# A change to a kernel

A Trainium2 kernel in raw Bass. Each change is traced through the code before it is run; then its result is given, and at the end why.

## The inputs

The reference program's inputs, by name, type and shape:

~~~text
x: float32 [32, 56, 256]
ctx_1024: float32 [32, 1500, 128]
mask_BxS2_bf1: bool [32, 1500]
L0_attn_Wq: float32 [256, 256]
L0_attn_bq: float32 [256]
L0_attn_Wk: float32 [256, 256]
L0_attn_bk: float32 [256]
L0_attn_Wv: float32 [256, 256]
L0_attn_bv: float32 [256]
L0_attn_Wo: float32 [256, 256]
L0_attn_bo: float32 [256]
L0_xattn_Wq: float32 [256, 2048]
L0_xattn_Wk: float32 [128, 1024]
L0_xattn_Wv: float32 [128, 1024]
L0_xattn_Wo: float32 [2048, 256]
L0_ffn_router_weight: float32 [8, 256]
L0_ffn_gate_up_proj: float32 [8, 352, 256]
L0_ffn_down_proj: float32 [8, 256, 176]
L0_ffn_sh_gate_w: float32 [704, 256]
L0_ffn_sh_up_w: float32 [704, 256]
L0_ffn_sh_down_w: float32 [256, 704]
L0_ffn_shared_gate_w: float32 [1, 256]
~~~

## The kernel

This version passes the check below. Parts that the changes do not touch are left out, as marked.

~~~python
from contextlib import ExitStack
import numpy as np
import concourse.bass as bass
from concourse import mybir
ALU = mybir.AluOpType
ACT = mybir.ActivationFunctionType
AX = mybir.AxisListType
F32 = mybir.dt.float32
F32R = mybir.dt.float32r
BF16 = mybir.dt.bfloat16
U8 = mybir.dt.uint8
B, S, F = 32, 56, 256
KC = F // 128
PAIR = 2 * S
NPAIR = B // 2
TILES = 4
BLK = TILES * PAIR
NBLK = NPAIR // TILES
# ... lines 19 to 31 left out
EXPERTS, I_MOE, I_SH = 8, 176, 704
NR = EXPERTS + 1
IW = EXPERTS * I_MOE + I_SH
IC = -(-IW // 128)
# ... lines 36 to 38 left out
    for semaphore, count in waits[:-1]:
        engine.wait_ge(semaphore, count)
    semaphore, count = waits[-1]
# ... lines 42 to 54 left out
def phase_a(nc, D, A_hi, A_lo, M_fold):
    with ExitStack() as ctx:
        def sb(name, shape, dt=F32):
            return ctx.enter_context(nc.sbuf_tensor(name, shape, dt))
        def sem(name):
            return ctx.enter_context(nc.semaphore("a_" + name))
        bank = [ctx.enter_context(nc.psum_tensor(f"a_bank{j}", [128, 512], F32)) for j in range(8)]
# ... lines 62 to 69 left out
        ident = sb("a_ident", [128, 128])
# ... lines 71 to 92 left out
        fold_loaded, loaded, x_loaded = sem("fold_loaded"), sem("loaded"), sem("x_loaded")
        folded, fold_taken, fold_rest = sem("folded"), sem("fold_taken"), sem("fold_rest")
        y_turned, yT_hi_done, yT_lo_done, yT_stored = sem("y_turned"), sem("yT_hi_done"), sem("yT_lo_done"), sem("yT_stored")
        half_set = sem("half_set")
# ... lines 97 to 103 left out
        p_done, z_done = sem("p_done"), sem("z_done")
# ... lines 105 to 121 left out
            def block_io(i, first=False):
                if not first:
                    sp.wait_ge(v_done, 2 * i)
                    sp.wait_ge(xb_done, i)
                sp.dma_start(xT[:], D["xT"][:, :, bass.ts(i, BLK)]).then_inc(x_loaded, 16)
                sp.dma_start(x[:], D["x"][:, bass.ts(i, TILES), :]).then_inc(x_loaded, 16)
                for t in range(TILES):
                    sp.wait_ge(y_done, TILES * i + t + 1)
                    sp.dma_start(D["y1"][:, bass.ds(i * TILES + t, 1), :], y[:, t:t + 1]).then_inc(y_stored, 16)
                sp.wait_ge(yT_lo_done, TILES * (i + 1))
                sp.dma_start(D["y1T_hi"][:, bass.ts(i, TILES)], yT_hi[:].bitcast(F32)).then_inc(yT_stored, 16)
                sp.dma_start(D["y1T_lo"][:, bass.ts(i, TILES)], yT_lo[:].bitcast(F32)).then_inc(yT_stored, 16)
# ... lines 134 to 139 left out
        def _(pe):
# ... lines 141 to 157 left out
            def block_pe(i, first=False):
# ... lines 159 to 185 left out
                for t in range(TILES):
                    pe.wait_ge(e_normed, TILES * i + t + 1)
                    for h in range(SA_HEADS):
                        mm = pe.transpose(bank[4 + t][0:PAIR, h * PAIR:(h + 1) * PAIR], e[:, t, h, :],
                                          ident[0:PAIR, 0:PAIR])
                    mm.then_inc(eT_done, 1)
                for t in range(TILES):
                    pe.wait_ge(eT_taken, TILES * i + t + 1)
                    for m in range(KC):
                        mm = pe.matmul(bank[t][:, m * 2 * PAIR:(m + 1) * 2 * PAIR], v[:, t, m * 128:(m + 1) * 128],
                                       eT[:, t, m * 2 * PAIR:(m + 1) * 2 * PAIR], start=True, stop=True)
                    mm.then_inc(o_done, 1)
                for t in range(TILES):
                    pe.wait_ge(o_taken, 2 * (TILES * i + t + 1))
                    for m in range(KC):
                        mm = pe.matmul(bank[4 + t][0:PAIR, 0:F], oT[:, t, m, :], saw[:, 3, m, :],
                                       start=(m == 0), stop=(m == KC - 1))
                    mm.then_inc(p_done, 1)
                for t in range(TILES):
                    pe.wait_ge(y_done, TILES * i + t + 1)
                    for kc in range(KC):
                        mm = pe.transpose(bank[4 + t][:, kc * PAIR:(kc + 1) * PAIR], y[:, t, kc * 128:(kc + 1) * 128],
# ... lines 208 to 213 left out
        def _(act):
# ... lines 215 to 219 left out
            def block_act(i, first=False):
                for m in range(KC):
                    act.wait_ge(qk_done, 4 * i + m + 1)
                    act.activation(qT[:, m, :], bank[m][:, 0:BLK], ACT.Identity,
                                   bias=bqk[:, 0, m:m + 1]).then_inc(qk_taken, 1)
                for m in range(KC):
                    act.wait_ge(qk_done, 4 * i + KC + m + 1)
                    for k in range(2):
                        own = slice(SA_D * k, SA_D * (k + 1))
                        act.activation(kT[own, k, m, :], bank[KC + m][own, 0:BLK], ACT.Identity,
                                       bias=bqk[own, 1, m:m + 1]).then_inc(qk_taken, 1)
                for t in range(TILES):
                    act.wait_ge(shift_done, TILES * i + t + 1)
                    for h in range(SA_HEADS):
                        act.activation(e[:, t, h, :], bank[t][0:PAIR, h * PAIR:(h + 1) * PAIR], ACT.Exp,
                                       bias=shift[:, t, h:h + 1], scale=float(SA_SCALE),
                                       accum_out=den[:, t, h:h + 1]).then_inc(e_done, 1)
                for t in range(TILES):
                    act.wait_ge(eT_done, TILES * i + t + 1)
                    act.copy(eT[:, t, :], bank[4 + t][0:PAIR, 0:SA_HEADS * PAIR]).then_inc(eT_taken, 1)
                for t in range(TILES):
                    act.wait_ge(y_turned, TILES * i + t + 1)
                    if not first:
                        act.wait_ge(yT_stored, 32 * i)
                    act.copy(yT_hi[:, t].rearrange("p k q -> p (k q)"), bank[4 + t][:, 0:KC * PAIR]).then_inc(yT_hi_done, 1)
# ... lines 245 to 248 left out
        def _(dve):
# ... lines 250 to 258 left out
            def block_dve(i, first=False):
# ... lines 260 to 306 left out
        def _(pool):
            pool.wait_ge(loaded, 16 * 11)
            pool.wait_ge(half_set, 1)
            def block_pool(i, first=False):
                pool.wait_ge(x_loaded, 32 * (i + 1))
                if not first:
                    pool.wait_ge(z_done, TILES * i)
                pool.tensor_tensor(xb[:], x[:], bo[:].unsqueeze(1).to_broadcast([PAIR, TILES, F]),
                                   ALU.add).then_inc(xb_done, 1)
                for t in range(TILES):
                    pool.wait_ge(var_done, TILES * i + t + 1)
                    pool.tensor_tensor(mv[:, t, 1:2], mv[:, t, 1:2], half[:], ALU.pow).then_inc(rstd_done, 1)
# ... lines 319 to 321 left out
def phase_b(nc, D, A_hi, A_lo, M_fold):
    with ExitStack() as ctx:
        def sb(name, shape, dt=F32):
            return ctx.enter_context(nc.sbuf_tensor("b_" + name, shape, dt))
        def sem(name):
            return ctx.enter_context(nc.semaphore("b_" + name))
        def ps(name):
            return ctx.enter_context(nc.psum_tensor("b_" + name, [128, 512], F32))
# ... lines 330 to 332 left out
        misc_bank = ps("misc")
        ident = sb("ident", [128, 128])
        ones_r = sb("ones_r", [2 * UNITS[0], 128], F32R)
        own_unit = [sb(f"own_unit{k}", [2 * UNITS[k], UNITS[k], 128]) for k in range(2)]
# ... lines 337 to 365 left out
        y2 = sb("y2", [PAIR, F])
# ... lines 367 to 370 left out
        res_loaded, y2_stored = sem("res_loaded"), sem("y2_stored")
# ... lines 372 to 379 left out
        z_done, stat_chain, var_done, rstd_done, y2_done = sem("z_done"), sem("stat_chain"), sem("var_done"), sem("rstd_done"), sem("y2_done")
# ... lines 381 to 463 left out
        def _(pe):
            pe.wait_ge(const_loaded, 16 * CONSTS)
            pe.wait_ge(const_set, 3)
            def queries(i, g, first):
# ... lines 468 to 473 left out
                for k in range(4):
                    out = score_bank[g % FILLS][:, k * PAIR:(k + 1) * PAIR]
                    terms = [(A, y, kc) for kc in range(KC) for A, y in ((A_hi, y1T_hi), (A_hi, y1T_lo), (A_lo, y1T_hi))]
                    for n, (A, y, kc) in enumerate(terms):
                        mm = pe.matmul(out, A[:, 4 * g + k, kc * 128:(kc + 1) * 128], y[:, kc, :],
                                       start=(n == 0), stop=(n == len(terms) - 1))
                mm.then_inc(q_done, 1)
            def fill(i, slot, m):
# ... lines 482 to 492 left out
                hi = q_hi[:, b].rearrange("p h q -> p (h q)")[:, r0:r0 + 128]
                lo = q_lo[:, b].rearrange("p h q -> p (h q)")[:, r0:r0 + 128]
# ... lines 495 to 497 left out
            def turn(i, n, first):
# ... lines 499 to 503 left out
                for u in range(units(slot)):
                    mm = pe.transpose(turn_bank[n % 3][0:CK, u * 128:(u + 1) * 128],
                                      p[slot % 2][:, u, c * CK:(c + 1) * CK], ident[:])
                mm.then_inc(turned, 1)
            def weigh(i, n, first):
# ... lines 509 to 516 left out
                hi, lo = c_hi[:, b, c * CD:(c + 1) * CD], c_lo[:, b, c * CD:(c + 1) * CD]
# ... lines 518 to 534 left out
            def project(i):
                pe.wait_ge(oT_done, OT_OPS * SLOTS * (i + 1))
                for h in range(XH):
                    mm = pe.matmul(misc_bank[0:PAIR, 0:F], oT[:, h].rearrange("p b q -> p (b q)"), M_fold[:, h, :],
# ... lines 539 to 561 left out
        def _(act):
# ... lines 563 to 571 left out
            def exps(i, slot, u):
# ... lines 573 to 601 left out
        def _(dve):
# ... lines 603 to 628 left out
            def p_rest(i, n):
                w = 128 * units(n // CH)
                dve.wait_ge(hi_done, STEPS * i + n + 1)
                dve.tensor_tensor(pT_lo[:, n % 3, 0:w], turn_bank[n % 3][0:CK, 0:w],
                                  pT_hi[:, n % 3, 0:w].bitcast(F32), ALU.subtract).then_inc(lo_done, 1)
            def reciprocals(i, slot):
# ... lines 635 to 638 left out
                dve.reciprocal(rden[:, 0:u], den[:, par, 0:u]).then_inc(rden_chain, 1)
                dve.wait_ge(rden_chain, RDEN * s + 2)
                dve.tensor_tensor(rden[:, 0:u], rden[:, 0:u], keep[:, 0:u], ALU.mult).then_inc(rden_chain, 1)
# ... lines 642 to 645 left out
                dve.tensor_tensor(rden_parts[:, u:2 * u], rden[:, 0:u], rden_r[:, 0:u].bitcast(F32),
                                  ALU.subtract).then_inc(rden_chain, 1)
            def rows(i, slot):
                u = units(slot)
                dve.wait_ge(rden_turned, SLOTS * i + slot + 1)
                dve.tensor_tensor(rden_rows[0:2 * u, 0:128 * u].rearrange("r (u q) -> r u q", u=u),
                                  misc_bank[0:2 * u, 0:128].unsqueeze(1).to_broadcast([2 * u, u, 128]),
                                  own_unit[slot % 2][:], ALU.mult).then_inc(rows_done, 1)
            def scale_out(i, slot, first):
# ... lines 655 to 663 left out
                else:
                    whole, r0 = range(shared + 1, XH), S - cut
                    part, q0 = slice(0, S - cut), cut
                cols = slice(r0, r0 + S * len(whole))
                dve.tensor_tensor(oT[:, whole[0]:whole[-1] + 1, b, :],
                                  misc_bank[:, cols].rearrange("p (h q) -> p h q", q=S),
                                  out_sb[:, cols].rearrange("p (h q) -> p h q", q=S), ALU.mult).then_inc(oT_done, 1)
                dve.tensor_tensor(oT[:, shared, b, q0:q0 + part.stop - part.start], misc_bank[:, part], out_sb[:, part],
                                  ALU.mult).then_inc(oT_done, 1)
            def norm(i):
                dve.wait_ge(proj_done, i + 1)
                dve.wait_ge(res_loaded, 16 * (i + 1))
                dve.tensor_tensor(z[:], misc_bank[0:PAIR, 0:F], y1_res[:], ALU.add).then_inc(z_done, 1)
                dve.wait_ge(z_done, i + 1)
                norm_stats(dve, z[:], stats[:], mv[:], stat_chain, 2 * i, (const_loaded, 32)).then_inc(var_done, 1)
            def norm_out(i, first=False):
# ... lines 680 to 682 left out
                dve.tensor_scalar(y2[:], z[:], mv[:, 0:1], mv[:, 1:2], ALU.subtract, ALU.mult).then_inc(y2_done, 1)
# ... lines 684 to 688 left out
            def lag_step(i, n, first, last=False):
                if at := lagging(i, n, TURN_LAG, first, last):
                    p_rest(*at)
                if n % CH == 5 and (at := lagging_slot(i, n, 2, first, last)):
                    scale_out(*at, first)
                if n % CH == 5 and (at := lagging_slot(i, n, 1, first, last)):
                    reciprocals(*at)
                if n % CH == 8 and (at := lagging_slot(i, n, 1, first, last)):
                    rows(*at)
                if n == CH + 6 and not first:
                    norm(i - 1)
# ... lines 700 to 704 left out
            with dve.Fori(1, NPAIR) as i:
                pair_dve(i)
            for n in range(STEPS, STEPS + PV_LAG + 1):
                lag_step(NPAIR - 1, n, False, last=True)
            norm(NPAIR - 1)
            norm_out(NPAIR - 1)
        @block.gpsimd
        def _(pool):
            pool.wait_ge(const_set, 1)
            def split(hi, lo, src, loaded, done, free, count, i, b, first):
                n = 2 * i + b
                waits = [(loaded, 16 * (n + 1))]
                if not first:
                    waits.append((free, count))
                wait_apart(pool, (const_set, 1), *waits)
                pool.tensor_scalar(hi[:, b, :], src[:], 1.0, 0.0, ALU.mult, ALU.add).then_inc(done, 1)
                pool.wait_ge(done, 2 * n + 1)
                pool.tensor_tensor(lo[:, b, :], src[:], hi[:, b, :].bitcast(F32), ALU.subtract).then_inc(done, 1)
            def mask_bias(i, b, first):
# ... lines 724 to 728 left out
                pool.tensor_scalar(mask_add[:, b, :], mask_in[:], BIG, -BIG, ALU.mult, ALU.add).then_inc(mask_ready, 1)
# ... lines 730 to 733 left out
                split(cT_hi, cT_lo, cT_in, cT_loaded, cT_split, fill_done, PFILLS * (i - 1) + FILLS * unit0[2 * b + 2],
                      i, b, first)
                mask_bias(i, b, first)
                split(c_hi, c_lo, c_in, c_loaded, c_split, pv_done, 2 * CH * (2 * i + b - 1), i, b, first)
            for b in range(2):
                batch(0, b, True)
            with pool.Fori(1, NPAIR) as i:
                batch(i, 0, False)
                batch(i, 1, False)
                rstd(i - 1)
            rstd(NPAIR - 1)
def phase_c(nc, D):
    with ExitStack() as ctx:
        def sb(name, shape, dt=F32):
            return ctx.enter_context(nc.sbuf_tensor("c_" + name, shape, dt))
        def sem(name):
            return ctx.enter_context(nc.semaphore("c_" + name))
        def ps(name):
# ... lines 752 to 975 stand in the diff
                    n = TILES * i + t
                    dve.wait_ge(rstd_done, n + 1)
                    if not first:
# ... lines 979 to 997 stand in the diff
        A_lo = ctx.enter_context(nc.sbuf_tensor("A_lo", [128, XH, F], F32R))
        M_fold = ctx.enter_context(nc.sbuf_tensor("M_fold", [128, XH, F], F32))
        phase_a(nc, D, A_hi, A_lo, M_fold)
        phase_b(nc, D, A_hi, A_lo, M_fold)
    phase_c(nc, D)
def layouts(x, ctx_1024, mask_BxS2_bf1, L0_attn_Wq, L0_attn_bq, L0_attn_Wk, L0_attn_bk, L0_attn_Wv, L0_attn_bv,
            L0_attn_Wo, L0_attn_bo, L0_xattn_Wq, L0_xattn_Wk, L0_xattn_Wv, L0_xattn_Wo, L0_ffn_router_weight,
            L0_ffn_gate_up_proj, L0_ffn_down_proj, L0_ffn_sh_gate_w, L0_ffn_sh_up_w, L0_ffn_sh_down_w,
            L0_ffn_shared_gate_w):
# ... lines 1007 to 1013 stand in the diff
        "ctx": ctx_1024.reshape(B, CK, CH * CD),
        "ctxT": ctx_1024.reshape(B, CK, CH, CD).transpose(0, 3, 2, 1).reshape(B, CD, CTX),
        "mask": mask_BxS2_bf1.view(np.uint8).reshape(B, CK, CH).transpose(0, 2, 1).reshape(B, CTX),
        "wq": rows(L0_attn_Wq), "wk": rows(L0_attn_Wk), "wv": rows(L0_attn_Wv), "wo": rows(L0_attn_Wo),
        "bq": L0_attn_bq.reshape(KC, 128).T, "bk": L0_attn_bk.reshape(KC, 128).T,
        "bv": L0_attn_bv, "bo": L0_attn_bo,
        "xwqT": L0_xattn_Wq.reshape(F, XH, 128).transpose(2, 1, 0),
# ... lines 1021 to 1030 stand in the diff
    f = np.float32
    own_q = np.zeros((2, PAIR), f)
# ... lines 1033 to 1041 stand in the diff
        for r in range(2 * units):
# ... lines 1043 to 1049 stand in the diff
    nc = bacc.Bacc("TRN2", target_bir_lowering=False, num_devices=1)
    arrays, D = {}, {}
    for name, a in {**layouts(**{k: np.asarray(v) for k, v in inputs.items()}), **constants()}.items():
        a = np.ascontiguousarray(a)
        arrays["in_" + name] = a
        D[name] = nc.dram_tensor("in_" + name, a.shape, mybir.dt.from_np(a.dtype), kind="ExternalInput").ap()
    D["y1"] = nc.dram_tensor("y1_store", (PAIR, NPAIR, F), F32, kind="Internal").ap()
    for name in ("y1T_hi", "y1T_lo"):
        D[name] = nc.dram_tensor(name + "_store", (128, NPAIR, KC, PAIR), F32, kind="Internal").ap()
    D["y2"] = nc.dram_tensor("y2_store", (PAIR, NPAIR, F), F32, kind="Internal").ap()
    D["out"] = nc.dram_tensor("out", (PAIR, NPAIR, F), F32, kind="ExternalOutput").ap()
    decoder_layer(nc, D)
    r = run_bass_kernel_spmd(nc, [arrays], core_ids=[0])
    return r.results[0]["out"].transpose(1, 0, 2).reshape(B, S, F)
~~~

## The check

Each version is built for the chip and then run in the instruction-level simulator with its race detector on. The run must end, and the outputs must be finite and agree with the reference within bounds. A version can fail by a data race, a semaphore race, a deadlock, NaN or inf, wrong values, a read of memory that it has not written, or a refusal by the build. The simulator fills memory that was never written with NaN and refuses most reads of bytes that still belong to an earlier tile. The race detector takes semaphore waits and drains, with what follows from them, as order. Queue order serves between TensorE's matmuls and transposes, except in the row-tile case below; on another engine it does not order a compute instruction's write after an earlier compute instruction's read, whatever the distance. It also counts as data races, when nothing orders them, two engines on one PSUM bank and 32-partition quadrant, reads included; two matmuls from different row tiles of one tiling mode into one bank and quadrant; and two Pool instructions in which different Q7 cores both read or both write the same 16 partitions, the cores being counted from each operand's start partition. A wait on an engine's compute instruction covers its earlier compute instructions. Most reads of SBUF or PSUM bytes last written under another tensor's name are refused, padding included.

## Change 1, to the kernel above

~~~diff
--- before.py
+++ after.py
@@ -752,224 +752,319 @@
             return ctx.enter_context(nc.psum_tensor("c_" + name, [128, 512], F32))
         gate_bank = [ps(f"gate{j}") for j in range(2)]
         up_bank = [ps(f"up{j}") for j in range(2)]
-        comb_bank = [ps(f"comb{j}") for j in range(2)]
         down_bank = [ps(f"down{j}") for j in range(2)]
-        w_gate = sb("w_gate", [128, KC, IW])
-        w_up = sb("w_up", [128, KC, IW])
-        w_down = sb("w_down", [128, IC, F])
+        comb_bank, misc_bank = ps("comb"), ps("misc")
+        W_IN, W_SLOTS = 2 * KC, 4
+        w_in = sb("w_in", [128, W_SLOTS, W_IN + 2, 128])
+        w_hi = sb("w_hi", [128, IC, W_IN + 2, 128], F32R)
+        w_lo = sb("w_lo", [128, IC, W_IN + 2, 128], F32R)
         w_route = sb("w_route", [128, KC, NR])
-        owner = sb("owner", [NR, IW])
+        owner_in = sb("owner_in", [2 * NR, IW])
+        owner = sb("owner", [2 * NR, IW], F32R)
         ident = sb("ident", [128, 128])
         rank = sb("rank", [PAIR, TILES, EXPERTS])
         half = sb("half", [PAIR, 1])
         y2 = sb("y2", [PAIR, TILES, F])
+        y2_res = sb("y2_res", [PAIR, TILES, F])
         y2T = sb("y2T", [128, KC, BLK])
+        y2T_hi = sb("y2T_hi", [128, KC, BLK], F32R)
+        y2T_lo = sb("y2T_lo", [128, KC, BLK], F32R)
         logit = sb("logit", [PAIR, TILES, NR])
         ex = sb("ex", [PAIR, TILES, NR])
         best = sb("best", [PAIR, 2, TILES])
         rest = sb("rest", [PAIR, TILES, EXPERTS])
         pick = sb("pick", [PAIR, 2, TILES, EXPERTS])
         first_of = sb("first_of", [PAIR, TILES])
+        total = sb("total", [PAIR, TILES])
         combine = sb("combine", [PAIR, TILES, NR])
-        total = sb("total", [PAIR, TILES])
-        combT = sb("combT", [NR, BLK])
+        combine_r = sb("combine_r", [PAIR, TILES, NR], F32R)
+        combine_parts = sb("combine_parts", [PAIR, TILES, 2 * NR])
+        combT = sb("combT", [2 * NR, BLK], F32R)
         act_g = sb("act_g", [128, 2, BLK])
         act_gu = sb("act_gu", [128, 2, BLK])
         h = sb("h", [128, 2, BLK])
-        sumT = sb("sumT", [128, KC, BLK])
+        H_DEEP = 3
+        h_hi = sb("h_hi", [128, H_DEEP, BLK], F32R)
+        h_lo = sb("h_lo", [128, H_DEEP, BLK], F32R)
         z = sb("z", [PAIR, TILES, F])
         y = sb("y", [PAIR, TILES, F])
         stats = sb("stats", [PAIR, TILES, 6])
         mv = sb("mv", [PAIR, TILES, 2])
-        loaded, y2_loaded, half_set = sem("loaded"), sem("y2_loaded"), sem("half_set")
+        loaded, y2_loaded, res_loaded, half_set = sem("loaded"), sem("y2_loaded"), sem("res_loaded"), sem("half_set")
+        owner_loaded, owner_set = sem("owner_loaded"), sem("owner_set")
+        w_loaded, w_hi_done, w_split = sem("w_loaded"), sem("w_hi_done"), sem("w_split")
         y2_turned, y2T_done, route_done = sem("y2_turned"), sem("y2T_done"), sem("route_done")
+        y2T_hi_done, y2T_lo_done = sem("y2T_hi_done"), sem("y2T_lo_done")
         route_chain, ex_done, combine_done = sem("route_chain"), sem("ex_done"), sem("combine_done")
         comb_turned, combT_done = sem("comb_turned"), sem("combT_done")
         gate_done, up_done, comb_done = sem("gate_done"), sem("up_done"), sem("comb_done")
-        silu_done, gu_done, h_done, down_done = sem("silu_done"), sem("gu_done"), sem("h_done"), sem("down_done")
-        sumT_done, sum_turned, z_done = sem("sumT_done"), sem("sum_turned"), sem("z_done")
+        silu_done, gu_done, h_done = sem("silu_done"), sem("gu_done"), sem("h_done")
+        h_hi_done, h_lo_done, down_done, z_done = sem("h_hi_done"), sem("h_lo_done"), sem("down_done"), sem("z_done")
         stat_chain, var_done, rstd_done = sem("stat_chain"), sem("var_done"), sem("rstd_done")
         y_done, y_stored = sem("y_done"), sem("y_stored")
-        LOADS = 4 + 2 + 3 + 5
+        LOADS = 4
         LOGITS = 4
-        CHAIN = LOGITS + 17
+        CHAIN = LOGITS + 21
+        TURN_AT, ROUTE_AT, LOGITS_AT, EXP_AT, PICK_AT, WEIGHTS_AT = (5, 6), 8, 9, 10, (11, 12), 13
         def rows_of(c):
             return min(128, IW - 128 * c)
+        def last_use(i, c, deep, first):
+            if c >= deep:
+                return IC * i + c - deep + 1
+            if first:
+                return None
+            return IC * (i - 1) + max(k for k in range(IC) if k % deep == c) + 1
+        def w_parts(c):
+            m = rows_of(c)
+            if m == 128:
+                return [(slice(0, 128), slice(0, W_IN + 2), slice(0, 128))]
+            return [(slice(0, 128), slice(0, W_IN), slice(0, m)), (slice(0, m), slice(W_IN, W_IN + 2), slice(0, 128))]
+        W_PARTS = [sum(len(w_parts(k)) for k in range(c + 1)) for c in range(IC)]
+        def every_block(engine, body):
+            body(0, True, False)
+            with engine.Fori(1, NBLK - 1) as i:
+                body(i, False, False)
+            body(NBLK - 1, False, True)
         block = ctx.enter_context(nc.Block())
         @block.sync
         def _(sp):
-            def inc(ins):
-                ins.then_inc(loaded, 16)
-            moe = EXPERTS * I_MOE
-            gu = D["gate_up"]
-            for kc in range(KC):
-                inc(sp.dma_start(w_gate[:, kc, 0:moe].rearrange("p (e n) -> p e n", e=EXPERTS), gu[:, kc, :, 0:I_MOE]))
-                inc(sp.dma_start(w_up[:, kc, 0:moe].rearrange("p (e n) -> p e n", e=EXPERTS), gu[:, kc, :, I_MOE:]))
-            inc(sp.dma_start(w_gate[:, :, moe:], D["sh_gate"]))
-            inc(sp.dma_start(w_up[:, :, moe:], D["sh_up"]))
-            mc, sc = moe // 128, I_SH // 128
-            inc(sp.dma_start(w_down[:, 0:mc, :], D["down"].rearrange("(c p) n -> p c n", p=128)))
-            inc(sp.dma_start(w_down[:, mc:mc + sc, :], D["sh_down"][0:sc * 128].rearrange("(c p) n -> p c n", p=128)))
-            inc(sp.dma_start(w_down[0:I_SH - sc * 128, mc + sc, :], D["sh_down"][sc * 128:]))
-            inc(sp.dma_start(w_route[:, :, 0:EXPERTS], D["route_w"]))
-            inc(sp.dma_start(w_route[:, :, EXPERTS:NR], D["route_sh"], allow_slow_non_contiguous=True))
-            inc(sp.dma_start(owner[:], D["owner"]))
-            inc(sp.dma_start(ident[:], D["ident"]))
-            inc(sp.dma_start(rank[:], D["rank"]))
-            def block_io(i, first=False):
+            sp.dma_start(y2[:], D["y2"][:, 0:TILES, :]).then_inc(y2_loaded, 16)
+            sp.dma_start(ident[:], D["ident"]).then_inc(loaded, 16)
+            sp.dma_start(w_route[:, :, 0:EXPERTS], D["route_w"]).then_inc(loaded, 16)
+            sp.dma_start(w_route[:, :, EXPERTS:NR], D["route_sh"], allow_slow_non_contiguous=True).then_inc(loaded, 16)
+            sp.dma_start(rank[:], D["rank"]).then_inc(loaded, 16)
+            for c in range(IC):
+                m = rows_of(c)
+                if c >= W_SLOTS:
+                    sp.wait_ge(w_split, W_PARTS[c - W_SLOTS])
+                sp.dma_start(w_in[:, c % W_SLOTS, 0:W_IN, 0:m], D["hidden"][:, :, 128 * c:128 * c + m]).then_inc(w_loaded, 16)
+                sp.dma_start(w_in[0:m, c % W_SLOTS, W_IN:, :].rearrange("p a n -> p (a n)"),
+                             D["down"][128 * c:128 * c + m]).then_inc(w_loaded, 16)
+                if c == 0:
+                    sp.dma_start(owner_in[:], D["owner"]).then_inc(owner_loaded, 16)
+            def block_io(i, first, last):
+                if not last:
+                    sp.wait_ge(y2_turned, KC * (i + 1))
+                    sp.dma_start(y2[:], D["y2"][:, bass.ts(i + 1, TILES), :]).then_inc(y2_loaded, 16)
                 if not first:
                     sp.wait_ge(z_done, TILES * i)
-                sp.dma_start(y2[:], D["y2"][:, bass.ts(i, TILES), :]).then_inc(y2_loaded, 16)
+                sp.dma_start(y2_res[:], D["y2"][:, bass.ts(i, TILES), :]).then_inc(res_loaded, 16)
                 for t in range(TILES):
                     sp.wait_ge(y_done, TILES * i + t + 1)
                     sp.dma_start(D["out"][:, bass.ds(i * TILES + t, 1), :], y[:, t:t + 1]).then_inc(y_stored, 16)
-            block_io(0, first=True)
-            with sp.Fori(1, NBLK) as i:
-                block_io(i)
+            every_block(sp, block_io)
             sp.wait_ge(y_stored, 16 * NPAIR)
         @block.tensor
         def _(pe):
             pe.wait_ge(loaded, 16 * LOADS)
-            def block_pe(i, first=False):
-                pe.wait_ge(y2_loaded, 16 * (i + 1))
-                if not first:
-                    pe.wait_ge(z_done, TILES * i)
-                for kc in range(KC):
-                    for t in range(TILES):
-                        mm = pe.transpose(gate_bank[kc][:, t * PAIR:(t + 1) * PAIR], y2[:, t, kc * 128:(kc + 1) * 128],
-                                          ident[0:PAIR, 0:PAIR])
-                    mm.then_inc(y2_turned, 1)
+            def turn_y2(i, kc, first=False):
+                if kc == 0:
+                    pe.wait_ge(y2_loaded, 16 * (i + 1))
+                    if not first:
+                        pe.wait_ge(combT_done, i)
+                else:
+                    pe.wait_ge(y2T_done, KC * i + kc)
+                for t in range(TILES):
+                    mm = pe.transpose(misc_bank[:, t * PAIR:(t + 1) * PAIR], y2[:, t, kc * 128:(kc + 1) * 128],
+                                      ident[0:PAIR, 0:PAIR])
+                mm.then_inc(y2_turned, 1)
+            def route(i):
                 pe.wait_ge(y2T_done, KC * (i + 1))
                 for t in range(TILES):
                     for kc in range(KC):
-                        mm = pe.matmul(up_bank[0][0:PAIR, t * NR:(t + 1) * NR], y2T[:, kc, t * PAIR:(t + 1) * PAIR],
+                        mm = pe.matmul(misc_bank[0:PAIR, t * NR:(t + 1) * NR], y2T[:, kc, t * PAIR:(t + 1) * PAIR],
                                        w_route[:, kc, :], start=(kc == 0), stop=(kc == KC - 1))
                 mm.then_inc(route_done, 1)
-                pe.wait_ge(combine_done, 2 * (i + 1))
-                for t in range(TILES):
-                    mm = pe.transpose(up_bank[1][0:NR, t * PAIR:(t + 1) * PAIR], combine[:, t, :], ident[0:PAIR, 0:PAIR])
+            def turn_combine(i):
+                pe.wait_ge(combine_done, i + 1)
+                for t in range(TILES):
+                    mm = pe.transpose(misc_bank[0:2 * NR, t * PAIR:(t + 1) * PAIR], combine_parts[:, t, :],
+                                      ident[0:PAIR, 0:PAIR])
                 mm.then_inc(comb_turned, 1)
-                pe.wait_ge(combT_done, i + 1)
-                def hidden(c):
-                    m, k = rows_of(c), c % 2
-                    cols = slice(128 * c, 128 * c + m)
-                    if c >= 2:
-                        pe.wait_ge(silu_done, IC * i + c - 1)
+            def hidden(i, c, first):
+                m = rows_of(c)
+                if first:
+                    pe.wait_ge(w_split, W_PARTS[c])
+                for j, (bank, free, done) in enumerate(((gate_bank[c % 2], silu_done, gate_done),
+                                                        (up_bank[c % 2], gu_done, up_done))):
+                    if (used := last_use(i, c, 2, first)) is not None:
+                        pe.wait_ge(free, used)
                     for kc in range(KC):
-                        mm = pe.matmul(gate_bank[k][0:m, 0:BLK], w_gate[:, kc, cols], y2T[:, kc, :],
-                                       start=(kc == 0), stop=(kc == KC - 1))
-                    mm.then_inc(gate_done, 1)
-                    if c >= 2:
-                        pe.wait_ge(gu_done, IC * i + c - 1)
-                    for kc in range(KC):
-                        mm = pe.matmul(up_bank[k][0:m, 0:BLK], w_up[:, kc, cols], y2T[:, kc, :],
-                                       start=(kc == 0), stop=(kc == KC - 1))
-                    mm.then_inc(up_done, 1)
-                    if c >= 2:
-                        pe.wait_ge(h_done, IC * i + c - 1)
-                    elif not first:
-                        pe.wait_ge(h_done, IC * i)
-                    pe.matmul(comb_bank[k][0:m, 0:BLK], owner[:, cols], combT[:], start=True, stop=True).then_inc(comb_done, 1)
-                def down(c):
-                    m = rows_of(c)
-                    pe.wait_ge(h_done, IC * i + c + 1)
-                    if c == 0 and not first:
-                        pe.wait_ge(sumT_done, KC * i)
-                    for f in range(KC):
-                        mm = pe.matmul(down_bank[f][:, 0:BLK], w_down[0:m, c, f * 128:(f + 1) * 128], h[0:m, c % 2, :],
-                                       start=(c == 0), stop=(c == IC - 1))
-                    mm.then_inc(down_done, 1)
-                for c in range(IC + 1):
-                    if c < IC:
-                        hidden(c)
-                    if c >= 1:
-                        down(c - 1)
-                pe.wait_ge(sumT_done, KC * (i + 1))
-                for t in range(TILES):
-                    for f in range(KC):
-                        mm = pe.transpose((gate_bank + up_bank)[t][0:PAIR, f * 128:(f + 1) * 128],
-                                          sumT[:, f, t * PAIR:(t + 1) * PAIR], ident[:])
-                    mm.then_inc(sum_turned, 1)
-            block_pe(0, first=True)
-            with pe.Fori(1, NBLK) as i:
-                block_pe(i)
+                        if c == 0 and j == 0:
+                            pe.wait_ge(y2T_lo_done, KC * i + kc + 1)
+                        w = KC * j + kc
+                        terms = ((w_hi, y2T_hi), (w_lo, y2T_hi), (w_hi, y2T_lo))
+                        for n, (a, b) in enumerate(terms):
+                            mm = pe.matmul(bank[0:m, 0:BLK], a[:, c, w, 0:m], b[:, kc, :],
+                                           start=(kc == 0 and n == 0), stop=(kc == KC - 1 and n == len(terms) - 1))
+                    mm.then_inc(done, 1)
+            def spread_combine(i, c, first):
+                m = rows_of(c)
+                if c == 0:
+                    pe.wait_ge(owner_set, 1)
+                    pe.wait_ge(combT_done, i + 1)
+                if not (first and c == 0):
+                    pe.wait_ge(h_done, IC * i + c)
+                pe.matmul(comb_bank[0:m, 0:BLK], owner[:, 128 * c:128 * c + m], combT[:], start=True,
+                          stop=True).then_inc(comb_done, 1)
+            def down(i, c, first):
+                m = rows_of(c)
+                if c == 0 and not first:
+                    pe.wait_ge(z_done, TILES * i)
+                pe.wait_ge(h_lo_done, IC * i + c + 1)
+                for t in range(TILES):
+                    terms = ((h_hi, w_hi), (h_hi, w_lo), (h_lo, w_hi))
+                    for n, (a, b) in enumerate(terms):
+                        mm = pe.matmul(down_bank[t // 2][0:PAIR, (t % 2) * F:(t % 2 + 1) * F],
+                                       a[0:m, c % H_DEEP, t * PAIR:(t + 1) * PAIR], b[0:m, c, W_IN:, :],
+                                       start=(c == 0 and t % 2 == 0 and n == 0),
+                                       stop=(c == IC - 1 and t % 2 == 1 and n == len(terms) - 1), skip_group_check=True)
+                mm.then_inc(down_done, 1)
+            def block_pe(i, first, last):
+                for s in range(IC + 2):
+                    if 2 <= s <= IC:
+                        spread_combine(i, s - 1, first)
+                    if s < IC:
+                        hidden(i, s, first)
+                    if s == 1:
+                        turn_combine(i)
+                        spread_combine(i, 0, first)
+                    if s >= 2:
+                        down(i, s - 2, first)
+                    if not last:
+                        if s in TURN_AT:
+                            turn_y2(i + 1, TURN_AT.index(s))
+                        if s == ROUTE_AT:
+                            route(i + 1)
+            for kc in range(KC):
+                turn_y2(0, kc, first=True)
+            route(0)
+            every_block(pe, block_pe)
         @block.scalar
         def _(act):
-            def block_act(i):
+            def copy_y2T(i, kc, first=False):
+                if kc == 0 and not first:
+                    act.wait_ge(y2T_lo_done, KC * i)
+                act.wait_ge(y2_turned, KC * i + kc + 1)
+                act.copy(y2T[:, kc, :], misc_bank[:, 0:BLK]).then_inc(y2T_done, 1)
+            def round_y2T(i, first=False):
+                act.wait_ge(y2T_done, KC * (i + 1))
+                if not first:
+                    act.wait_ge(up_done, IC * i)
                 for kc in range(KC):
-                    act.wait_ge(y2_turned, KC * i + kc + 1)
-                    act.copy(y2T[:, kc, :], gate_bank[kc][:, 0:BLK]).then_inc(y2T_done, 1)
+                    act.copy(y2T_hi[:, kc, :], y2T[:, kc, :]).then_inc(y2T_hi_done, 1)
+            def router_exp(i):
                 act.wait_ge(route_chain, CHAIN * i + LOGITS)
                 act.activation(ex[:], logit[:], ACT.Exp).then_inc(ex_done, 1)
+            def copy_combT(i):
                 act.wait_ge(comb_turned, i + 1)
-                act.copy(combT[:], up_bank[1][0:NR, 0:BLK]).then_inc(combT_done, 1)
-                for c in range(IC):
-                    m = rows_of(c)
-                    act.wait_ge(gate_done, IC * i + c + 1)
-                    if c >= 2:
-                        act.wait_ge(gu_done, IC * i + c - 1)
-                    act.activation(act_g[0:m, c % 2, :], gate_bank[c % 2][0:m, 0:BLK], ACT.Silu).then_inc(silu_done, 1)
-                for f in range(KC):
-                    act.wait_ge(down_done, IC * (i + 1))
-                    act.copy(sumT[:, f, :], down_bank[f][:, 0:BLK]).then_inc(sumT_done, 1)
-            block_act(0)
-            with act.Fori(1, NBLK) as i:
-                block_act(i)
+                act.copy(combT[:], misc_bank[0:2 * NR, 0:BLK]).then_inc(combT_done, 1)
+            def silu(i, c, first):
+                m = rows_of(c)
+                if (used := last_use(i, c, 2, first)) is not None:
+                    act.wait_ge(gu_done, used)
+                act.wait_ge(gate_done, IC * i + c + 1)
+                act.activation(act_g[0:m, c % 2, :], gate_bank[c % 2][0:m, 0:BLK], ACT.Silu).then_inc(silu_done, 1)
+            def round_h(i, c, first):
+                m = rows_of(c)
+                if (used := last_use(i, c, H_DEEP, first)) is not None:
+                    act.wait_ge(down_done, used)
+                act.wait_ge(h_done, IC * i + c + 1)
+                act.copy(h_hi[0:m, c % H_DEEP, :], h[0:m, c % 2, :]).then_inc(h_hi_done, 1)
+            def block_act(i, first, last):
+                for s in range(IC + 1):
+                    if s < IC:
+                        silu(i, s, first)
+                    if s == 1:
+                        copy_combT(i)
+                    if s == IC and not last:
+                        round_y2T(i + 1)
+                    if s >= 1:
+                        round_h(i, s - 1, first)
+                    if not last:
+                        if s in TURN_AT:
+                            copy_y2T(i + 1, TURN_AT.index(s))
+                        if s == EXP_AT:
+                            router_exp(i + 1)
+            for kc in range(KC):
+                copy_y2T(0, kc, first=True)
+            round_y2T(0, first=True)
+            router_exp(0)
+            act.wait_ge(owner_loaded, 16)
+            act.copy(owner[:], owner_in[:]).then_inc(owner_set, 1)
+            every_block(act, block_act)
         @block.vector
         def _(dve):
             dve.memset(half[:], -0.5).then_inc(half_set, 1)
             dve.wait_ge(loaded, 16 * LOADS)
-            def block_dve(i, first=False):
-                steps = 0
+            def wide(ap):
+                return ap.unsqueeze(2).to_broadcast([PAIR, TILES, EXPERTS])
+            logits, exps = logit[:, :, 0:EXPERTS], ex[:, :, 0:EXPERTS]
+            def chain(i, done):
                 def link(ins):
-                    nonlocal steps
-                    steps += 1
+                    nonlocal done
+                    done += 1
                     ins.then_inc(route_chain, 1)
-                    dve.wait_ge(route_chain, CHAIN * i + steps)
-                def wide(ap):
-                    return ap.unsqueeze(2).to_broadcast([PAIR, TILES, EXPERTS])
-                logits, exps = logit[:, :, 0:EXPERTS], ex[:, :, 0:EXPERTS]
+                    dve.wait_ge(route_chain, CHAIN * i + done)
+                return link
+            def shifted_logits(i):
+                link = chain(i, 0)
                 dve.wait_ge(route_done, i + 1)
-                link(dve.tensor_copy(logit[:], up_bank[0][0:PAIR, 0:TILES * NR].rearrange("p (t n) -> p t n", t=TILES)))
+                link(dve.tensor_copy(logit[:], misc_bank[0:PAIR, 0:TILES * NR].rearrange("p (t n) -> p t n", t=TILES)))
                 link(dve.tensor_reduce(best[:, 0, :], logits, AX.X, ALU.max))
                 link(dve.tensor_scalar(logit[:, :, EXPERTS:NR], logit[:, :, EXPERTS:NR], -1.0, None, ALU.mult))
                 link(dve.tensor_tensor(logits, logits, wide(best[:, 0, :]), ALU.subtract))
-                assert steps == LOGITS
-                dve.wait_ge(ex_done, i + 1)
-                for k in range(2):
-                    src = exps if k == 0 else rest[:]
-                    link(dve.tensor_reduce(best[:, k, :], src, AX.X, ALU.max))
-                    link(dve.tensor_tensor(pick[:, k], src, wide(best[:, k, :]), ALU.is_equal))
-                    link(dve.tensor_tensor(pick[:, k], pick[:, k], rank[:], ALU.mult))
-                    link(dve.tensor_reduce(first_of[:], pick[:, k], AX.X, ALU.max))
-                    link(dve.tensor_tensor(pick[:, k], rank[:], wide(first_of[:]), ALU.is_equal))
-                    if k == 0:
-                        link(dve.tensor_scalar(rest[:], pick[:, 0], -2.0, None, ALU.mult))
-                        link(dve.tensor_tensor(rest[:], rest[:], exps, ALU.add))
+            def pick_largest(i, k):
+                link = chain(i, LOGITS + 7 * k)
+                if k == 0:
+                    dve.wait_ge(ex_done, i + 1)
+                src = exps if k == 0 else rest[:]
+                link(dve.tensor_reduce(best[:, k, :], src, AX.X, ALU.max))
+                link(dve.tensor_tensor(pick[:, k], src, wide(best[:, k, :]), ALU.is_equal))
+                link(dve.tensor_tensor(pick[:, k], pick[:, k], rank[:], ALU.mult))
+                link(dve.tensor_reduce(first_of[:], pick[:, k], AX.X, ALU.max))
+                link(dve.tensor_tensor(pick[:, k], rank[:], wide(first_of[:]), ALU.is_equal))
+                if k == 0:
+                    link(dve.tensor_scalar(rest[:], pick[:, 0], -2.0, None, ALU.mult))
+                    link(dve.tensor_tensor(rest[:], rest[:], exps, ALU.add))
+            def combine_weights(i, first=False):
+                link = chain(i, LOGITS + 12)
                 link(dve.tensor_tensor(pick[:, 0], pick[:, 0], pick[:, 1], ALU.add))
                 link(dve.tensor_tensor(pick[:, 0], pick[:, 0], exps, ALU.mult))
                 link(dve.tensor_reduce(total[:], pick[:, 0], AX.X, ALU.add))
                 link(dve.reciprocal(total[:], total[:]))
                 link(dve.tensor_scalar(ex[:, :, EXPERTS:NR], ex[:, :, EXPERTS:NR], 1.0, None, ALU.add))
+                link(dve.reciprocal(combine[:, :, EXPERTS:NR], ex[:, :, EXPERTS:NR]))
+                link(dve.tensor_tensor(combine[:, :, 0:EXPERTS], pick[:, 0], wide(total[:]), ALU.mult))
+                link(dve.tensor_copy(combine_r[:], combine[:]))
                 if not first:
                     dve.wait_ge(comb_turned, i)
-                dve.reciprocal(combine[:, :, EXPERTS:NR], ex[:, :, EXPERTS:NR]).then_inc(combine_done, 1)
-                dve.tensor_tensor(combine[:, :, 0:EXPERTS], pick[:, 0], wide(total[:]), ALU.mult).then_inc(combine_done, 1)
-                assert steps == CHAIN
-                for c in range(IC):
-                    m, k, n = rows_of(c), c % 2, IC * i + c
-                    dve.wait_ge(silu_done, n + 1)
-                    dve.wait_ge(up_done, n + 1)
-                    dve.tensor_tensor(act_gu[0:m, k, :], up_bank[k][0:m, 0:BLK], act_g[0:m, k, :], ALU.mult).then_inc(gu_done, 1)
-                    dve.wait_ge(gu_done, n + 1)
-                    dve.wait_ge(comb_done, n + 1)
-                    if c >= 2:
-                        dve.wait_ge(down_done, n - 1)
-                    dve.tensor_tensor(h[0:m, k, :], comb_bank[k][0:m, 0:BLK], act_gu[0:m, k, :], ALU.mult).then_inc(h_done, 1)
+                link(dve.tensor_copy(combine_parts[:, :, 0:NR], combine_r[:].bitcast(F32)))
+                dve.tensor_tensor(combine_parts[:, :, NR:], combine[:], combine_r[:].bitcast(F32),
+                                  ALU.subtract).then_inc(combine_done, 1)
+            def gated(i, c):
+                m, k = rows_of(c), c % 2
+                dve.wait_ge(silu_done, IC * i + c + 1)
+                dve.wait_ge(up_done, IC * i + c + 1)
+                dve.tensor_tensor(act_gu[0:m, k, :], up_bank[k][0:m, 0:BLK], act_g[0:m, k, :], ALU.mult).then_inc(gu_done, 1)
+            def weighed(i, c):
+                m, k = rows_of(c), c % 2
+                dve.wait_ge(gu_done, IC * i + c + 1)
+                dve.wait_ge(comb_done, IC * i + c + 1)
+                dve.tensor_tensor(h[0:m, k, :], comb_bank[0:m, 0:BLK], act_gu[0:m, k, :], ALU.mult).then_inc(h_done, 1)
+            def h_rest(i, c):
+                m = rows_of(c)
+                dve.wait_ge(h_hi_done, IC * i + c + 1)
+                dve.tensor_tensor(h_lo[0:m, c % H_DEEP, :], h[0:m, c % 2, :], h_hi[0:m, c % H_DEEP, :].bitcast(F32),
+                                  ALU.subtract).then_inc(h_lo_done, 1)
+            def norm(i, first):
+                dve.wait_ge(down_done, IC * (i + 1))
+                dve.wait_ge(res_loaded, 16 * (i + 1))
+                for t in range(TILES):
+                    dve.tensor_tensor(z[:, t, :], down_bank[t // 2][0:PAIR, (t % 2) * F:(t % 2 + 1) * F], y2_res[:, t, :],
+                                      ALU.add).then_inc(z_done, 1)
                 for t in range(TILES):
                     n = TILES * i + t
-                    dve.wait_ge(sum_turned, n + 1)
-                    dve.tensor_tensor(z[:, t, :], (gate_bank + up_bank)[t][0:PAIR, 0:F], y2[:, t, :], ALU.add).then_inc(z_done, 1)
                     dve.wait_ge(z_done, n + 1)
                     norm_stats(dve, z[:, t, :], stats[:, t, :], mv[:, t, :], stat_chain, 2 * n, (loaded, 16)).then_inc(var_done, 1)
                 for t in range(TILES):
@@ -979,19 +1074,55 @@
                         dve.wait_ge(y_stored, 16 * (n - TILES + 1))
                     dve.tensor_scalar(y[:, t, :], z[:, t, :], mv[:, t, 0:1], mv[:, t, 1:2],
                                       ALU.subtract, ALU.mult).then_inc(y_done, 1)
-            block_dve(0, first=True)
-            with dve.Fori(1, NBLK) as i:
-                block_dve(i)
+            def block_dve(i, first, last):
+                for s in range(IC + 2):
+                    if s >= 2:
+                        h_rest(i, s - 2)
+                    if 2 <= s <= IC:
+                        weighed(i, s - 1)
+                    if s < IC:
+                        gated(i, s)
+                    if s == 1:
+                        weighed(i, 0)
+                    if not last:
+                        if s == LOGITS_AT:
+                            shifted_logits(i + 1)
+                        if s in PICK_AT:
+                            pick_largest(i + 1, PICK_AT.index(s))
+                        if s == WEIGHTS_AT:
+                            combine_weights(i + 1)
+                norm(i, first)
+            shifted_logits(0)
+            for k in range(2):
+                pick_largest(0, k)
+            combine_weights(0, first=True)
+            every_block(dve, block_dve)
         @block.gpsimd
         def _(pool):
             pool.wait_ge(half_set, 1)
-            def block_pool(i):
+            def y2T_rest(i):
+                for kc in range(KC):
+                    pool.wait_ge(y2T_hi_done, KC * i + kc + 1)
+                    pool.tensor_tensor(y2T_lo[:, kc, :], y2T[:, kc, :], y2T_hi[:, kc, :].bitcast(F32),
+                                       ALU.subtract).then_inc(y2T_lo_done, 1)
+            def split_weights(c):
+                pool.wait_ge(w_loaded, 32 * (c + 1))
+                parts = w_parts(c)
+                for n, (rows, blocks, cols) in enumerate(parts):
+                    src, hi, lo = w_in[rows, c % W_SLOTS, blocks, cols], w_hi[rows, c, blocks, cols], w_lo[rows, c, blocks, cols]
+                    pool.tensor_scalar(hi, src, 1.0, 0.0, ALU.mult, ALU.add).then_inc(w_hi_done, 1)
+                    pool.wait_ge(w_hi_done, W_PARTS[c] - len(parts) + n + 1)
+                    pool.tensor_tensor(lo, src, hi.bitcast(F32), ALU.subtract).then_inc(w_split, 1)
+            def block_pool(i, first, last):
+                if not last:
+                    y2T_rest(i + 1)
                 for t in range(TILES):
                     pool.wait_ge(var_done, TILES * i + t + 1)
                     pool.tensor_tensor(mv[:, t, 1:2], mv[:, t, 1:2], half[:], ALU.pow).then_inc(rstd_done, 1)
-            block_pool(0)
-            with pool.Fori(1, NBLK) as i:
-                block_pool(i)
+            y2T_rest(0)
+            for c in range(IC):
+                split_weights(c)
+            every_block(pool, block_pool)
 def decoder_layer(nc, D):
     with ExitStack() as ctx:
         A_hi = ctx.enter_context(nc.sbuf_tensor("A_hi", [128, XH, F], F32R))
@@ -1007,7 +1138,9 @@
     def rows(w):
         return w.reshape(KC, 128, -1).transpose(1, 0, 2)
     tokens = x.reshape(NPAIR, PAIR, F)
-    moe = L0_ffn_gate_up_proj.transpose(2, 0, 1).reshape(KC, 128, EXPERTS, 2 * I_MOE)
+    moe = L0_ffn_gate_up_proj.reshape(EXPERTS, 2, I_MOE, F)
+    gate = np.concatenate([moe[:, 0].reshape(-1, F), L0_ffn_sh_gate_w])
+    up = np.concatenate([moe[:, 1].reshape(-1, F), L0_ffn_sh_up_w])
     return {
         "x": tokens.transpose(1, 0, 2),
         "xT": rows(x.reshape(B * S, F).T),
@@ -1021,10 +1154,8 @@
         "xwkT": L0_xattn_Wk.reshape(CD, XKV, 128).transpose(2, 1, 0),
         "xwvT": L0_xattn_Wv.reshape(CD, XKV, 128).transpose(2, 1, 0),
         "xwo": L0_xattn_Wo.reshape(XH, 128, F).transpose(1, 0, 2),
-        "gate_up": moe.transpose(1, 0, 2, 3),
-        "sh_gate": rows(L0_ffn_sh_gate_w.T), "sh_up": rows(L0_ffn_sh_up_w.T),
-        "down": L0_ffn_down_proj.transpose(0, 2, 1).reshape(EXPERTS * I_MOE, F),
-        "sh_down": L0_ffn_sh_down_w.T,
+        "hidden": np.concatenate([rows(gate.T), rows(up.T)], axis=1),
+        "down": np.concatenate([L0_ffn_down_proj.transpose(0, 2, 1).reshape(-1, F), L0_ffn_sh_down_w.T]),
         "route_w": rows(L0_ffn_router_weight.T), "route_sh": rows(L0_ffn_shared_gate_w.T),
     }
 def constants():
@@ -1033,9 +1164,9 @@
     own_q[0, :S] = own_q[1, S:] = 1
     other_k = np.zeros((2, SA_HEADS, PAIR), f)
     other_k[0, :, S:] = other_k[1, :, :S] = -BIG
-    owner = np.zeros((NR, IW), f)
+    owner = np.zeros((2, NR, IW), f)
     for n in range(IW):
-        owner[min(n // I_MOE, EXPERTS), n] = 1
+        owner[:, min(n // I_MOE, EXPERTS), n] = 1
     own_unit = {}
     for k, units in enumerate(UNITS):
         own_unit[f"own_unit{k}"] = np.zeros((2 * units, units, 128), f)
@@ -1043,7 +1174,7 @@
             own_unit[f"own_unit{k}"][r, r % units] = 1
     rank = np.broadcast_to(np.arange(EXPERTS, 0, -1, dtype=f), (PAIR, TILES, EXPERTS))
     return {"ident": np.eye(128, dtype=f), "own_q": own_q, "other_k": other_k.reshape(2, -1),
-            **own_unit, "owner": owner, "rank": rank}
+            **own_unit, "owner": owner.reshape(2 * NR, IW), "rank": rank}
 def kernel(**inputs):
     import concourse.bacc as bacc
     from concourse.bass_utils import run_bass_kernel_spmd
~~~

### Trace

1. Hunks in order.
- Phase C allocations: weights become `w_in` (4 slots), `w_hi`/`w_lo` (F32R). New names are `owner_in`, `y2_res`, `y2T_hi/lo`, `combine_r`, `combine_parts`, `h_hi/h_lo`. Banks: gate 2, up 2, down 2, `comb_bank`, `misc_bank`.
- `LOADS` 4, `CHAIN` 25; helpers `last_use`, `w_parts`, `every_block`.
- sync: chunked weight loads on `w_loaded`, early `y2` load, separate `y2_res`.
- tensor, scalar, vector: software pipeline over steps `s`, with next block's router inside.
- gpsimd: `y2T_rest`, `split_weights`, then pow.
- `layouts`/`constants`: `hidden`, `down`, `owner` doubled.

2. Space and shapes. IW = 8*176+704 = 2112, IC = 17, last chunk 64 rows, BLK = 448, NBLK = 4. Bytes per partition: `w_in` 12288, `w_hi`+`w_lo` 104448, owners 16896, `y2`/`y2_res` 8192, three `y2T` 10752, `combT` 1792, `act_g`/`act_gu`/`h` 10752, `h_hi/h_lo` 10752, `z`/`y` 8192, a few KiB small. About 183 KiB at most, under the roughly 208 KiB usable. Eight banks exactly.

3. Last chunk: is anything unwritten read? Chunk 16 loads `w_in[:,0,0:4,0:64]` and `w_in[0:64,0,4:6,:]`. `w_parts(16)` splits exactly these two rectangles. `hidden` reads `a[:, 16, w, 0:64]`, `down` reads `b[0:64, 16, W_IN:, :]` and `a[0:64,...]`. All written. `W_PARTS` is 1..16, then 18; `w_hi_done` targets are 17 and 18 for its two parts, consistent.

4. `w_loaded`. Chunks 0..3 issue eight DMAs with no wait, and the pool waits `32*(c+1)`. Could increments of chunk 1 meet the wait for chunk 0? On silicon yes: the Trainium skill warns that two in-flight DMAs sharing a semaphore can satisfy a prefix count early. Whether the check objects is another matter. Unchanged lines already use a prefix count over several in-flight transfers: `y_stored` has four stores per block without waits between, and DVE waits `16 * (n - TILES + 1)`, which at block 1, t=0 is 16 with up to 64 coming. That version passes, which is evidence that one queue's completions count in order here, though not proof for loads. This remains the main residual risk.

5. Slot reuse: chunk c≥4 waits `w_split, W_PARTS[c-4]`, incremented by the last pool read of that slot. The pool's earlier `tensor_scalar` read is covered by `pool.wait_ge(w_hi_done, ...)`. Closed.

6. `misc_bank` chain for block 0: turn kc0, ACT copy, turn kc1 after `y2T_done` 1, route after 2, DVE copy, `turn_combine` after `combine_done` 1, ACT copy, `combT_done` 1. Block 1's `turn_y2(1,0)` waits `combT_done, 1`. Every change of engine carries a wait. Route's four groups run one after another, so a later clearing of bits harms no open sum.

7. `y2T` rewritten during block i at s=5,6: earlier readers are `route(i)`, `round_y2T(i)` and Pool. ACT waits `y2T_lo_done, KC*(i+1)`, which covers Pool and ACT; `y2_turned` comes from a PE instruction after `route`. `y2T_hi` waits `up_done, IC*(i+1)`, after every hidden matmul; `y2T_lo` follows through `y2T_hi_done`. Ordered.

8. Router count: 4 + 7 + 5 + links in `combine_weights` (9: add, mult, reduce, reciprocal, add, reciprocal, mult, two copies) = 25 = `CHAIN`. Starts 0, 4, 11, 16 match. `combine` is rewritten next block before `comb_turned` is waited: is the old unlinked subtract's read finished? It precedes many gated operations, and `dve.wait_ge(gu_done,...)` on later ones covers it. `combine_parts`, which PE reads, is written after `comb_turned, i`.

9. DVE same-engine reuse, two slots. `gated(s)` overwrites `act_gu` read by `weighed(s-2)`: `h_rest(s-2)` before it waits `h_hi_done`, and ACT got there through `h_done` of that `weighed`. `weighed(c)` overwrites `h` read by `h_rest(c-2)`: it waits `gu_done` of `gated(c)`, issued after that `h_rest`. For c=0 of a later block, `gated(0)` follows the old `h_rest(16)`. These hold.

10. Three-deep `h_hi`: `last_use(i,0,3)` is 17(i-1)+16, chunk 15; c=1 gives chunk 16, c=2 chunk 14. `round_h` waits `down_done` there; `down` had waited `h_lo_done`. `h_lo` inherits the order through `h_hi_done`. For two slots, c=0 gives 17i and c=1 gives 17(i-1)+16, right for odd IC.

11. `comb_bank`: `spread_combine(c)` waits `h_done, IC*i+c`, the previous reader, also across blocks. `combT` rewrite waits `comb_turned`, later on PE than the old spreads.

12. `down_bank` holds two tiles per bank. `start` only at c=0, even t, n=0 clears the whole bank; the odd tile's first matmul finds clear bits and overwrites, the idiom the Trainium skill allows for disjoint columns. Block i+1 waits `z_done, TILES*i` in its own index, so all four reads are done. K is 128 or 64 from partition 0, so row tile positions do not differ within a mode. The moving operand `[m,2,128]` feeds a `[112,256]` output; its 256 elements are contiguous and counts agree, though no printed line shows a matmul with that rank mismatch.

13. Deadlock, step s=1: PE hidden(1), `turn_combine`, spread(0); ACT silu(1), `copy_combT`, round_h(0); DVE gated(1), weighed(0). No cycle. s=5/6: `turn_y2` kc1 waits ACT's s=5 copy, after round_h(4), after weighed(4), after PE spread(4) at s=5. Then PE route at 8, DVE 9, ACT 10, DVE 11-13. SP's `y2` load at block i needs only block i-1 stores and `y2_turned, KC*(i+1)`, which PE reaches before block i. Start: Pool's `y2T_rest(0)` needs the small loads issued before the weights. End: ACT s=17 `round_y2T` needs hidden(16) at PE s=16; Pool then reaches pow for `norm(i)`. No loop found.

14. Values. `hidden` is gate kc0,kc1, up kc0,kc1, matching `w = KC*j + kc`. `down` rows are expert-major, then shared. `owner` rows 0:9 and 9:18 match high and low halves in `combine_parts`. Each split product keeps three terms, leaving only the low-by-low term out. `owner_in` and `combT` use all 18 rows, all written.

15. Weighing: the bank, slot and chain counts close. The riskiest new access is the Pool read of `w_in` under shared `w_loaded`; its line is `pool.wait_ge(w_loaded, 32 * (c + 1))`, a full prefix count on one queue, supported by the `y_stored` pattern in the passing version but not proved. If it fails, a race report on that read or wait is the likeliest form. The forecast is a pass.

Verdict before the run: it passes the check (chance of passing: 77 in 100).

### Result

The version failed with a semaphore race.

~~~text
SemaphoreRace: Pool (I-7538) waits for semaphore $173 c_w_loaded >= 32, which can be met by SP (I-4489) (incremented it to 16), SP (I-4490) (incremented it to 32) and also by SP (I-4496) (incremented it to 112), SP (I-4497) (incremented it to 128): on hardware the wait may pass after either.
~~~

## Trying a fix

Step 4 named this risk. Chunk 0's I-4489 and I-4490 make 32 on `c_w_loaded`; I-4496 and I-4497, chunk 3's, need no Pool progress. Each slot needs its own count, renewed only after `w_split`. The printed prefix wait on `y_stored` gets a whole-block count.

~~~diff
--- before.py
+++ after.py
@@ -793,5 +793,6 @@
         loaded, y2_loaded, res_loaded, half_set = sem("loaded"), sem("y2_loaded"), sem("res_loaded"), sem("half_set")
         owner_loaded, owner_set = sem("owner_loaded"), sem("owner_set")
-        w_loaded, w_hi_done, w_split = sem("w_loaded"), sem("w_hi_done"), sem("w_split")
+        w_loaded = [sem(f"w_loaded{k}") for k in range(W_SLOTS)]
+        w_hi_done, w_split = sem("w_hi_done"), sem("w_split")
         y2_turned, y2T_done, route_done = sem("y2_turned"), sem("y2T_done"), sem("route_done")
         y2T_hi_done, y2T_lo_done = sem("y2T_hi_done"), sem("y2T_lo_done")
@@ -838,7 +839,8 @@
                 if c >= W_SLOTS:
                     sp.wait_ge(w_split, W_PARTS[c - W_SLOTS])
-                sp.dma_start(w_in[:, c % W_SLOTS, 0:W_IN, 0:m], D["hidden"][:, :, 128 * c:128 * c + m]).then_inc(w_loaded, 16)
+                sp.dma_start(w_in[:, c % W_SLOTS, 0:W_IN, 0:m],
+                             D["hidden"][:, :, 128 * c:128 * c + m]).then_inc(w_loaded[c % W_SLOTS], 16)
                 sp.dma_start(w_in[0:m, c % W_SLOTS, W_IN:, :].rearrange("p a n -> p (a n)"),
-                             D["down"][128 * c:128 * c + m]).then_inc(w_loaded, 16)
+                             D["down"][128 * c:128 * c + m]).then_inc(w_loaded[c % W_SLOTS], 16)
                 if c == 0:
                     sp.dma_start(owner_in[:], D["owner"]).then_inc(owner_loaded, 16)
@@ -1072,5 +1074,5 @@
                     dve.wait_ge(rstd_done, n + 1)
                     if not first:
-                        dve.wait_ge(y_stored, 16 * (n - TILES + 1))
+                        dve.wait_ge(y_stored, 16 * TILES * i)
                     dve.tensor_scalar(y[:, t, :], z[:, t, :], mv[:, t, 0:1], mv[:, t, 1:2],
                                       ALU.subtract, ALU.mult).then_inc(y_done, 1)
@@ -1107,5 +1109,5 @@
                                        ALU.subtract).then_inc(y2T_lo_done, 1)
             def split_weights(c):
-                pool.wait_ge(w_loaded, 32 * (c + 1))
+                pool.wait_ge(w_loaded[c % W_SLOTS], 32 * (c // W_SLOTS + 1))
                 parts = w_parts(c)
                 for n, (rows, blocks, cols) in enumerate(parts):
~~~

Each slot's count rises by 32 per chunk, and its next loads follow `w_split`, which follows the Pool wait, so no uncounted increment can meet it. The `y_stored` wait then asks for all stores of earlier blocks, while later stores need `y_done`, which follows the wait at t=0; at t=1 to 3 they follow the counted increments or the wait. Three more semaphores are needed. A second fault hidden in the long pipeline weighs most. Chance of passing: 77 in 100.

The patched version passed the check.

The run confirms that one semaphore per slot clears the report and that no other fault shows; the patched version was not run on a chip. For the loads it is a cure, and all four slots may still be in flight together. The `y_stored` hunk was not tested alone and no message named that wait, so a need for it is not proven: it asks tile 0 for all four earlier stores instead of one.

## Why change 1 failed

The rule is in the message and in the Trainium skill's DMA page: a load's 16 increments come from engines that finish independently, so a prefix count over loads in flight does not identify which have landed. Before the change, phase C's weights loaded once under a wait for the full `16 * LOADS`.

On hardware Pool could read stale weights: that page reports stale reads on trn2 when two DMAs in flight shared a semaphore. This kernel was not run to look for them.

The trace in hindsight. Step 4 went wrong. It asked the right question and named the early-count hazard, then excused it: "is evidence that one queue's completions count in order here". The analogy was not checked, and its "four stores per block without waits between" is false: each store of `y` first waits `sp.wait_ge(y_done, TILES * i + t + 1)`.

Stores of the earlier block may still be in flight together, but a later load follows them on SP. In the version before the change it is the next block's load of `y2`: PE waits for it on `y2_loaded`, and DVE reaches `y_stored` only after that PE work. In the changed version it is the next block's residual load, and `norm` waits for `res_loaded` before it reaches `y_stored`. The weight loads have no such later load between them and Pool's wait. Whether that is why the checker accepts the stores was not tested; an accepted case elsewhere proves no order for the loads.

Step 15 repeated the error as "a full prefix count on one queue", and forecast a pass. Its fallback, a race report on that wait, was right in place. The patched version changed the stores' wait too, so its pass does not settle whether the old one was sound here.

To carry over. When a change streams several DMAs through slots, check that every increment on a wait's semaphore that the wait does not count is ordered after the wait, or after the increments that it counts, unless what the waiting engine has already waited for proves the value reached. If later slots' loads share the semaphore without such an order, a partial count does not tell which loads have landed, even from one issuing queue.
